# A change to a kernel

A Trainium2 kernel in raw Bass. Each change is traced through the code before it is run; then its result is given, and at the end why.

## The inputs

From the reference program:

~~~python
kernel_name = 'mk_flamingo_gated_d2_seqx_r4_8cd950'
~~~

The reference program's inputs, by name, type and shape:

~~~text
x: float32 [4, 1024, 256]
ctx_1024: float32 [4, 154, 256]
g_xattn: float32 [2]
g_ffn: float32 [2]
L0_xattn_gamma_media: float32 [256]
L0_xattn_beta_media: float32 [256]
L0_xattn_gamma_lat: float32 [256]
L0_xattn_beta_lat: float32 [256]
L0_xattn_Wq: float32 [256, 1024]
L0_xattn_bq: float32 [1024]
L0_xattn_Wkv: float32 [256, 2048]
L0_xattn_bkv: float32 [2048]
L0_xattn_Wo: float32 [1024, 256]
L0_xattn_bo: float32 [256]
L0_ffn_router_w: float32 [256, 64]
L0_ffn_router_b: float32 [64]
L0_ffn_w1: float32 [64, 256, 64]
L0_ffn_b1: float32 [64, 64]
L0_ffn_w2: float32 [64, 64, 256]
L0_ffn_b2: float32 [64, 256]
L0_ffn_sw1: float32 [2, 256, 512]
L0_ffn_sb1: float32 [2, 512]
L0_ffn_sw2: float32 [2, 512, 256]
L0_ffn_sb2: float32 [2, 256]
L1_xattn_Wq: float32 [256, 256]
L1_xattn_Wk: float32 [256, 256]
L1_xattn_Wv: float32 [256, 256]
L1_xattn_Wo: float32 [256, 256]
L1_xattn_bo: float32 [256]
L1_ffn_w1: float32 [1024, 256]
L1_ffn_conv_w: float32 [1024, 1, 3]
L1_ffn_conv_b: float32 [1024]
L1_ffn_w2: float32 [256, 1024]
~~~

## The kernel

This version passes the check below. Parts that the changes do not touch are left out, as marked.

~~~python
from contextlib import ExitStack
import numpy as np
import concourse.bass as bass
from concourse import mybir
F32 = mybir.dt.float32
F32R = mybir.dt.float32r
BF16 = mybir.dt.bfloat16
ACT = mybir.ActivationFunctionType
ALU = mybir.AluOpType
AX = mybir.AxisListType
P = 128
BATCH, SEQ, DIM = 4, 1024, 256
CTX = 154
TOKENS = BATCH * SEQ
TILES = TOKENS // P
KT = DIM // P
CH = 512
# ... lines 18 to 23 left out
        self.eng, self.sem, self.base, self.k, self.start, self.per = eng, sem, 0, 0, 0, 0
    def step(self, ins):
        ins.then_inc(self.sem, 1)
        self.k += 1
        return self.k
    def wait(self, k=None):
# ... lines 30 to 47 left out
R_BLK = -(-R_KV // P)
# ... lines 49 to 53 left out
def resample_stage(nc, xres, ident, A):
    with ExitStack() as ctx:
        def sb(name, shape, dt=F32):
            return ctx.enter_context(nc.sbuf_tensor("x0_" + name, shape, dt))
        def sem(name):
            return nc.alloc_semaphore("x0_" + name)
# ... lines 60 to 69 left out
        pth, ptl = sb("pth", [P, 2, R_BLK, 2 * P], F32R), sb("ptl", [P, 2, R_BLK, 2 * P], F32R)
# ... lines 71 to 82 left out
        ps = ctx.enter_context(nc.psum_tensor("x0_ps", [P, 8, CH], F32))
        scores = ps[:, 0:3, 0:SN]
        SFROM = (R_KV - SN, 0, SN)
        PORDER = ((2 * SN, R_KV, 0), (0, SN, SN - DUP), (SN, 2 * SN, 2 * SN - DUP))
        TURN, PV, JOB = 3, 5, 6
# ... lines 88 to 95 left out
        s_done, s_read, exp_done, turned, hi_done, lo_done = (
            sem(n) for n in ("s_done", "s_read", "exp_done", "turned", "hi_done", "lo_done"))
        pv_done, o_high, o_split, y_done, y_added = (sem(n) for n in ("pv_done", "o_high", "o_split", "y_done", "y_added"))
        block = ctx.enter_context(nc.Block())
        STEPS = 2 * TPB
# ... lines 101 to 110 left out
        NX, NF, NS, NV, NJ = len(XJOBS), 8, 5, 3, len(JOBS)
# ... lines 112 to 164 left out
        def _(sp):
# ... lines 166 to 209 left out
        def _(pool):
# ... lines 211 to 224 left out
            def low(n, m):
                f, h, l = split_parts(n, m)
                pool.wait_ge(job_high, n.split + m + 1)
                pool.tensor_tensor(l, f, h.bitcast(F32), ALU.subtract).then_inc(job_low, 1)
# ... lines 229 to 257 left out
        def _(act):
# ... lines 259 to 265 left out
            def job(n, m):
# ... lines 267 to 278 left out
                if kind == "v":
                    at = PORDER[m - NS][2]
# ... lines 281 to 288 left out
            def step(w, b, it, blag, jobs, norm):
                for n, m in jobs:
                    job(n, m)
                v = w - LAG
                if (blag is not None or v >= 0) and v < STEPS:
                    for g, (lo, hi) in enumerate(GRP):
                        act.wait_ge(turned, 3 * (STEPS * it + v) + g + 1 + 12)
                        act.activation(pth[:, (v // 2) % 2, lo:hi, (v % 2) * P:(v % 2 + 1) * P],
                                       ps[:, TURN + (v + g) % 2, 0:(hi - lo) * P].rearrange("p (n t) -> p n t", t=P),
                                       ACT.Copy).then_inc(hi_done, 1)
                if w < STEPS:
                    act.wait_ge(s_read, STEPS * it + w + 1 + 1)
                    act.activation(p[:, w % 4, DUP:DUP + R_KV], p[:, w % 4, DUP:DUP + R_KV], ACT.Exp, bias=nmx[:, w % 2:w % 2 + 1], scale=-1.0,
                                   accum_out=sums[:, w:w + 1]).then_inc(exp_done, 1)
                u = (w - LAG - 2) // 2
                if w % 2 == 0 and (blag is not None or u >= 0):
                    act.wait_ge(pv_done, UNITS * it + u + 1)
                    act.activation(oh[:, :], ps[:, PV, 0:2 * P], ACT.Copy).then_inc(o_high, 1)
# ... lines 307 to 311 left out
        def _(dve):
# ... lines 313 to 374 left out
            def lows(it, v, gs):
                for g in gs:
# ... lines 377 to 379 left out
                    dve.tensor_tensor(ptl[dst], ps[:, TURN + (v + g) % 2, 0:(hi - lo) * P].rearrange("p (n t) -> p n t", t=P),
                                      pth[dst].bitcast(F32), ALU.subtract).then_inc(lo_done, 1)
            def step(w, b, it, blag, jobs, norm):
# ... lines 383 to 386 left out
                behind = blag is not None
# ... lines 388 to 390 left out
                if w < STEPS:
                    W = STEPS * it + w
                    dve.wait_ge(s_done, W + 1)
                    dve.wait_ge(turned, 3 * W + 3)
# ... lines 395 to 399 left out
                if w % 2 == 0 and (behind or u >= 0):
                    dve.wait_ge(o_high, UNITS * it + u + 1)
                    dve.tensor_tensor(ol[:, :], ps[:, PV, 0:2 * P], oh[:, :].bitcast(F32), ALU.subtract).then_inc(o_split, 1)
                u = (w - LAG - 3) // 2
                if w % 2 == 1 and (behind or u >= 0):
# ... lines 405 to 408 left out
                    dve.tensor_scalar(rt[:, :], rt[:, :], tg[:, 0:1], None, ALU.mult).then_inc(rt_made, 1)
# ... lines 410 to 424 left out
        def _(pe):
            pe.sem_inc(y_done, UNITS)
            pe.sem_inc(turned, 12)
# ... lines 428 to 474 left out
            def turn(it, v, gs):
                V = STEPS * it + v
                for g in gs:
                    lo, hi = GRP[g]
                    if g == 0:
                        pe.wait_ge(exp_done, V + 1)
                    pe.wait_ge(lo_done, 3 * V + g + 1)
# ... lines 482 to 484 left out
                    last.then_inc(turned, 1)
            def score(it, w):
# ... lines 487 to 492 left out
                last.then_inc(s_done, 1)
            def values(it, u):
# ... lines 495 to 498 left out
                pe.wait_ge(lo_done, 6 * (U + 1) + 2)
# ... lines 500 to 516 left out
            def step(w, b, it, blag, jobs, norm):
                for n, m in jobs:
                    job(n, m)
                behind = blag is not None
                v = w - LAG
                if (behind or v >= 0) and v < STEPS:
                    turn(it, v, (0, 1))
                if w < STEPS:
                    if w % TPB == 0:
                        pe.wait_ge(job_low, 2 * NS * it + NX * (b + 1) + NS * (w // TPB + 1) + 2)
                    score(it, w)
                if (behind or v >= 0) and v < STEPS:
                    turn(it, v, (2,))
                u = (w - LAG - 2) // 2
                if w % 2 == 0 and (behind or u >= 0):
                    values(it, u)
                u = (w - LAG - 3) // 2
                if w % 2 == 1 and (behind or u >= 0):
                    project(it, u)
# ... lines 536 to 546 left out
def moe_stage(nc, xres, ident, A):
    with ExitStack() as ctx:
        def sb(name, shape, dt=F32):
            return ctx.enter_context(nc.sbuf_tensor("moe_" + name, shape, dt))
        def sem(name):
            return nc.alloc_semaphore("moe_" + name)
# ... lines 553 to 575 left out
        ps = ctx.enter_context(nc.psum_tensor("moe_ps", [P, 8, CH], F32))
        HID, REP, OUT, TURN = 0, 2, 4, 6
# ... lines 578 to 582 left out
        normed, turned, kept, routed, lg_kept, lg_turned, shifted, exped = (
            sem(n) for n in ("normed", "turned", "kept", "routed", "lg_kept", "lg_turned", "shifted", "exped"))
# ... lines 585 to 611 left out
        def _(sp):
            for dst, src in ((rw[:, :, :], A["L0_ffn_router_w"].rearrange("(k p) e -> p k e", p=P)),
# ... lines 614 to 620 left out
                with nc.allow_non_contiguous_dma(reason='small columns'):
                    sp.dma_start(dst, src).then_inc(d_const, 16)
            for g in range(GROUPS):
                if g:
                    sp.wait_ge(w_split, 2 * g)
                for k in range(KT):
                    if g:
                        e = slice(2 * GB * (g - 1), 2 * GB * g)
                        src = A["L0_ffn_w1"][e, k * P:(k + 1) * P, :]
                    else:
                        src = A["L0_ffn_sw1"][:, k * P:(k + 1) * P, :]
                    sp.dma_start(w1r[:, k, :].rearrange("p (e h) -> p e h", h=src.shape[2]),
                                 src.rearrange("e p h -> p e h")).then_inc(d_w, 16)
                if g:
                    src = A["L0_ffn_w2"][e].rearrange("(q e) h d -> (e h) q d", e=2)
                else:
                    src = A["L0_ffn_sw2"].rearrange("s (b p) d -> p (s b) d", p=P)
                sp.dma_start(w2r[:, :, :], src).then_inc(d_w, 16)
        @block.gpsimd
        def _(pool):
# ... lines 641 to 648 left out
            for g in range(GROUPS):
                with pool.Fori(0, CHUNKS // 2) as cc:
                    for j in range(2):
                        n = g * CHUNKS + 2 * cc + j
                        src = lnT[:, :, bass.ds((2 * cc + j) * CH, CH)]
                        pool.wait_ge(x_free, n + 1)
                        if g == 0:
                            pool.wait_ge(kept, 2 * (2 * cc + j) + 2)
                        pool.sem_inc(alone, 1)
                        pool.tensor_copy(xh[:, j, :, :], src).then_inc(x_high, 1)
                        pool.wait_ge(x_high, n + 1)
                        pool.sem_inc(alone, 1)
                        pool.tensor_tensor(xl[:, j, :, :], src, xh[:, j, :, :].bitcast(F32), ALU.subtract).then_inc(x_split, 1)
        @block.scalar
        def _(act):
# ... lines 664 to 670 left out
            def w_high(g, part):
# ... lines 672 to 676 left out
                act.activation(h[:, :, :], r[:, :, :], ACT.Copy).then_inc(w_highs, 1)
            act.wait_ge(pick_raw, 1)
            act.activation(pick[:, :, :], lnT[:, 0, :].rearrange("p (e h) -> p e h", h=EH), ACT.Copy).then_inc(pick_set, 1)
# ... lines 680 to 684 left out
            for c in range(CHUNKS):
                for k in range(KT):
                    act.wait_ge(turned, KT * c + k + 1)
                    act.activation(lnT[:, k, c * CH:(c + 1) * CH], ps[:, KT * (c % 4) + k, :], ACT.Copy).then_inc(kept, 1)
            for g in range(GROUPS):
# ... lines 690 to 697 left out
                def step(c, j, q, before):
                    n = g * CHUNKS + c
                    u = n * GB + q
                    act.wait_ge(hid_done, u + 1)
                    if g:
                        act.wait_ge(gate_done, u + 1 - R0)
                        dst, bias = sil, b1[:, (g - 1) * GB + q:(g - 1) * GB + q + 1]
                    else:
                        act.wait_ge(g_split, u + 1)
                        dst, bias = gf, sb1[:, q:q + 1]
                    act.activation(dst[:, q % 2, :], ps[:, HID + q % 2, :], ACT.Silu, bias=bias).then_inc(silu_done, 1)
                    if q == LAG - 1 and before:
                        keep_y(n - 1)
                    if g == 0 and q == 1:
                        act.wait_ge(routed, n + 1)
                        act.activation(lgT[:, :], ps[0:EXPERTS, REP, :], ACT.Copy).then_inc(lg_kept, 1)
                    if g == 0 and q == 4:
                        act.wait_ge(shifted, n + 1)
                        act.activation(pr[:, :, :], lg[:, :, :], ACT.Exp).then_inc(exped, 1)
                    if g == 0 and q == GB - 1:
                        act.wait_ge(cw_turned, n + 1)
                        act.activation(cwT[:, bass.ds(c * CH, CH)], ps[:, REP + 1, :], ACT.Copy).then_inc(cw_kept, 1)
# ... lines 720 to 726 left out
        def _(dve):
# ... lines 728 to 742 left out
            dve.tensor_scalar(tsb2[:, :], tsb2[:, :], tg[:, 0:1], None, ALU.mult).then_inc(consts, 1)
            own.link(dve.tensor_copy(b2h[:, :], b2r[:, :]))
            dve.tensor_tensor(b2l[:, :], b2r[:, :], b2h[:, :].bitcast(F32), ALU.subtract).then_inc(b2_split, 1)
            def w_low(g, part):
# ... lines 747 to 750 left out
                dve.tensor_tensor(l[:, :, :], r[:, :, :], h[:, :, :].bitcast(F32), ALU.subtract).then_inc(w_split, 1)
            dve.wait_ge(rooted, 1)
            newton_rsqrt(own, dve, var[:, :], root[:, :], rstd[:, :])
            for c in range(CHUNKS):
                if c >= 2:
                    dve.wait_ge(turned, KT * (c - 1))
                for t in range(TPC):
                    n = TPC * c + t
                    dve.tensor_scalar(xn[c % 2][:, t, :], xres[:, n, :], mv[:, n, 0:1], rstd[:, n:n + 1],
                                      ALU.subtract, ALU.mult).then_inc(normed, 1)
# ... lines 761 to 763 left out
            def route(c, part):
                own = Chain(dve, route_sem)
                own.base, own.k = ROUTE_STEPS * c, ROUTE_DONE[part]
                if part == 0:
# ... lines 768 to 771 left out
                    dve.tensor_tensor(lg[:, :, :], lg[:, :, :], over(s4[:, :]), ALU.subtract).then_inc(shifted, 1)
# ... lines 773 to 789 left out
                else:
# ... lines 791 to 794 left out
                    dve.tensor_tensor(cwp[:, :, 1, :], rep[:, :, :], cwp[:, :, 0, :].bitcast(F32), ALU.subtract).then_inc(cw_ready, 1)
# ... lines 796 to 800 left out
            for g in range(GROUPS):
                def step(c, j, q, before):
                    n = g * CHUNKS + c
                    u = n * GB + q
                    dve.wait_ge(silu_done, u + 1 + FREE)
                    if g:
                        dve.wait_ge(rep_done, u + 1 - R0)
                        dve.tensor_tensor(gf[:, q % 2, :], sil[:, q % 2, :], ps[:, REP + q % 2, :], ALU.mult).then_inc(gate_done, 1)
                        dve.wait_ge(gate_done, u + 1 - R0 + FREE)
                    dve.wait_ge(out_done, u + 1)
                    dve.tensor_copy(gh[:, q % 2, :], gf[:, q % 2, :]).then_inc(high_done, 1)
                    dve.wait_ge(high_done, u + 1)
                    dve.tensor_tensor(gl[:, q % 2, :], gf[:, q % 2, :], gh[:, q % 2, :].bitcast(F32),
                                      ALU.subtract).then_inc(g_split, 1)
                    if q == LAG + 1 and before:
                        add_y(n - 1, c - 1)
                    if g == 0 and 3 <= q < 7:
                        route(c, q - 3)
# ... lines 819 to 824 left out
        def _(pe):
# ... lines 826 to 828 left out
            for c in range(CHUNKS):
                pe.wait_ge(normed, TPC * (c + 1))
                if c >= 4:
                    pe.wait_ge(kept, KT * (c - 3))
                for k in range(KT):
                    for t in range(TPC):
                        last = pe.transpose(ps[:, KT * (c % 4) + k, t * P:(t + 1) * P], xn[c % 2][:, t, k * P:(k + 1) * P], ident[:, :])
                    last.then_inc(turned, 1)
            pe.wait_ge(kept, KT * CHUNKS)
# ... lines 838 to 907 left out
                def step(c, j, q, before):
                    n = g * CHUNKS + c
                    hidden(g, n, j, q, weights(c))
                    if g == 0 and q == 1:
                        logits(n, lnT[:, :, bass.ds(c * CH, CH)])
                    if g == 0 and q == 2:
                        turn_logits(n)
                    if q == LAG + 1 and before:
                        turn_y(n - 1)
                    if q >= LAG:
                        project(g, n, q - LAG, weights(c))
                    elif before:
                        project(g, n - 1, GB - LAG + q, None)
                    if g == 0 and q == GB - 1:
                        turn_weights(n)
# ... lines 923 to 926 left out
C_HEADS, C_DH = 16, 16
C_QH = 4
C_QUARTERS = C_HEADS // C_QH
C_QD = C_QH * C_DH
C_TAIL = 32
C_DUP = P + C_TAIL - CTX
C_DIAG = P + C_DH
C_NEG = -1.0e30
def ctx_attention_stage(nc, xres, ident, A):
    with ExitStack() as ctx:
        def sb(name, shape, dt=F32):
            return ctx.enter_context(nc.sbuf_tensor("x1_" + name, shape, dt))
        def sem(name):
            return nc.alloc_semaphore("x1_" + name)
        names = ("L1_xattn_Wq", "L1_xattn_Wk", "L1_xattn_Wv", "L1_xattn_Wo")
        Q = C_QUARTERS
        p = sb("p", [P, 2, 2, C_QH * CTX])
        wraw = p[:, :, :, :].rearrange("p a t j -> p (a t j)")[:, 0:4 * 2 * DIM].rearrange("p (w o d) -> p w o d", w=4, o=2)
        raw = sb("raw", [P, 2 * BATCH * DIM])
# ... lines 946 to 967 stand in the diff
        ones = sb("ones", [P, P])
# ... lines 969 to 976 stand in the diff
        st, mv = sb("st", [P, TILES, 6]), sb("mv", [P, TILES, 2])
        var, root, rstd = sb("var", [P, TILES]), sb("root", [P, TILES]), sb("rstd", [P, TILES])
        y = sb("y", [P, 2, DIM])
        xTh, xTl = sb("xTh", [P, KT, 2 * P], F32R), sb("xTl", [P, KT, 2 * P], F32R)
        pt = sb("pt", [P, 2, 2, C_QH * C_TAIL])
        nmx = sb("nmx", [P, 2, C_QH])
        of, rs = sb("of", [P, 2 * P]), sb("rs", [P, 2 * P])
        ps = ctx.enter_context(nc.psum_tensor("x1_ps", [P, 8, CH], F32))
        TURN, PV, WO = 4, 6, 7
        d_in, set_up, dve_own, pool_own = sem("d_in"), sem("set_up"), sem("dve_own"), sem("pool_own")
        pre_done, pre_hi, pre_lo = sem("pre_done"), sem("pre_hi"), sem("pre_lo")
# ... lines 988 to 995 stand in the diff
        tail_kept = sem("tail_kept")
        block = ctx.enter_context(nc.Block())
        CPB = TPB // 2
        STEPS = CPB * Q
# ... lines 1000 to 1006 stand in the diff
            with eng.Fori(0, BATCH - 1) as b:
                for w in range(LOOP, STEPS):
                    step(b, w, True, True)
                for w in range(LOOP):
                    step(b + 1, w, True, True)
            for w in range(LOOP, END):
                step(BATCH - 1, w, True, False)
        def behind(w, lag, period, before):
            v = w - lag
            return v // period if v % period == 0 and v < STEPS and (before or v >= 0) else None
        NJOB = 20
        def job_out(n, src):
            if n == 1:
                dup = src[:, 0:2 * DIM].rearrange("p (a d) -> p a d", d=C_QD).unsqueeze(2).broadcast_to([P, KT * Q, 2, C_QD])
                return (dup, *(t.rearrange("p k (g r d) -> p (k g) r d", r=2, d=C_QD) for t in (wkh, wkl)))
            if n < 4:
                return src[:, 0:2 * DIM], wh[n][:, :, :].rearrange("p k d -> p (k d)"), wl[n][:, :, :].rearrange("p k d -> p (k d)")
            if n < 8:
                k, b = (n % 4) // 2, 2 * (n % 2)
                return (src[:, 0:2 * CTX], *(t[:, k, b:b + 2, :].rearrange("p b j -> p (b j)") for t in (cth, ctl)))
# ... lines 1027 to 1034 stand in the diff
            if j < 2:
                return ps[:, turn_bank(v, j), 0:C_QH * P].rearrange("p (n t) -> p n t", t=P)
            return ps[:, turn_bank(v, j), 0:2 * P]
        def turn_dst(t, v, j):
            return t[:, v % 2, 0:C_QH, j * P:(j + 1) * P] if j < 2 else t[:, v % 2, C_QH, :]
        @block.sync
        def _(sp):
# ... lines 1042 to 1044 left out
            sp.dma_start(ctxB, A["ctx_1024"][:, P:CTX, :].rearrange("b j d -> j b d")).then_inc(d_in, 16)
# ... lines 1046 to 1049 left out
        @block.gpsimd
        def _(pool):
            own = Chain(pool, pool_own)
            own.step(pool.memset(ones[:, :], 1.0))
# ... lines 1054 to 1061 stand in the diff
            own.link(pool.affine_select(out=hmask2[:, :], in_=hmask2[:, :], compare_op=ALU.is_ge, fill=0.0, base=C_DH - 1,
                                        pattern=[[C_DH, 2 * C_QH]], channel_multiplier=-1))
            own.step(pool.tensor_tensor(hmask[:, :], hmask2[:, 0:C_QH], hmask2[:, C_QH:2 * C_QH], ALU.add))
            own.wait()
            own.step(pool.affine_select(out=hlow[:, 0, :], in_=hmask[:, :], compare_op=ALU.is_ge, fill=0.0, base=C_QD - 1,
                                        pattern=[[0, C_QH]], channel_multiplier=-1))
            own.step(pool.affine_select(out=hlow[:, 1, :], in_=hmask[:, :], compare_op=ALU.is_ge, fill=0.0, base=-C_QD,
                                        pattern=[[0, C_QH]], channel_multiplier=1))
            own.link(pool.affine_select(out=tmask[:, :, :], in_=tmask[:, :, :], compare_op=ALU.is_ge, fill=0.0, base=-C_DUP,
                                        pattern=[[-C_TAIL, C_QH], [0, C_DH]], channel_multiplier=1))
            own.link(pool.affine_select(out=tmask[:, :, :], in_=tmask[:, :, :], compare_op=ALU.is_ge, fill=0.0, base=C_TAIL - 1,
                                        pattern=[[C_TAIL, C_QH], [0, C_DH]], channel_multiplier=-1))
            own.link(pool.affine_select(out=cm[:, :, :, :], in_=cm[:, :, :, :], compare_op=ALU.is_ge, fill=C_NEG, base=0,
                                        pattern=[[P, 2], [0, 2], [-1, CTX]], channel_multiplier=1))
            own.step(pool.tensor_copy(causal[:, :, :, :], cm[:, :, :, :]))
# ... lines 1077 to 1085 stand in the diff
            pool.wait_ge(pre_lo, NJOB)
            def spread_k(b, g):
                for s, d, m in ((kTh, kkh, hmask[:, :]), (kTl, kkl, hlow[:, g % 2, :])):
                    pool.tensor_tensor(d[:, g, :, :], s[:, g, bass.ds(b, 1), :].bitcast(F32).broadcast_to([P, C_QH, CTX]),
# ... lines 1090 to 1102 stand in the diff
                pool.sem_inc(alone_pool, 1)
                tail = p[:, w % 2, :, :].rearrange("p t (h j) -> p t h j", j=CTX)[:, :, :, CTX - C_TAIL:CTX]
                pool.tensor_copy(pt[:, w % 2, :, :].rearrange("p t (h j) -> p t h j", j=C_TAIL), tail).then_inc(tail_kept, 1)
            def step(b, w, before, after):
                u = behind(w, 4, 2, before)
                if u is not None:
                    U, S, i = TPB * b + u, CPB * b + u // 2, (u // 2) % 2
                    pool.wait_ge(o_recip, U + 1)
                    pool.sem_inc(alone_pool, 1)
                    pool.wait_ge(o_read, U + 1 + O0)
                    pool.sem_inc(alone_pool, 1)
                    pool.tensor_tensor(of[:, :], of[:, :], rs[:, :], ALU.mult).then_inc(o_normed, 1)
                    pool.wait_ge(wo_done, S - 1 + WO0)
                    pool.sem_inc(alone_pool, 1)
                    pool.wait_ge(o_normed, U + 1)
                    pool.sem_inc(alone_pool, 1)
                    pool.tensor_copy(oh[:, i, u % 2, :], of[:, :]).then_inc(o_high, 1)
                    pool.wait_ge(o_high, U + 1)
                    pool.sem_inc(alone_pool, 1)
                    pool.tensor_tensor(ol[:, i, u % 2, :], of[:, :], oh[:, i, u % 2, :].bitcast(F32), ALU.subtract).then_inc(o_split, 1)
                if w < STEPS:
                    keep_tail(b, w)
                if STEPS - Q <= w < STEPS and after:
                    g = w - (STEPS - Q)
                    pool.wait_ge(s_done, 2 * (STEPS * b + w) + 2)
                    pool.sem_inc(alone_pool, 1)
                    spread_k(b + 1, g)
                if w == STEPS - 1 and after:
                    pool.wait_ge(pv_done, STEPS * (b + 1) - Q + 1)
                    pool.sem_inc(alone_pool, 1)
                    spread_v(b + 1, 0)
                if w < Q - 1 and before:
                    pool.wait_ge(pv_done, STEPS * b - Q + w + 2)
                    pool.sem_inc(alone_pool, 1)
                    spread_v(b, w + 1)
# ... lines 1138 to 1140 left out
            steps(pool, step)
        @block.scalar
        def _(act):
            act.sem_inc(exp_done, EXP0)
            act.wait_ge(d_in, 16 * ND)
            act.activation(tg[:, :], tg[:, :], ACT.Tanh).then_inc(tanhed, 1)
            for n in range(NJOB):
                src, h, _ = job_out(n, ps[:, n % 8, :])
                act.wait_ge(pre_done, n + 1)
                act.activation(h, src, ACT.Copy).then_inc(pre_hi, 1)
                if n == 9:
                    for t, c in zip(tails, (cth, ctl)):
                        for k in range(KT):
                            src = c[:, k, :, CTX - C_TAIL:CTX].bitcast(F32).unsqueeze(2).broadcast_to([P, BATCH, P // C_TAIL, C_TAIL])
                            act.activation(t[:, k, :, :, :], src, ACT.Copy).then_inc(tails_set, 1)
            act.wait_ge(stats, 1)
            act.activation(root[:, :], var[:, :], ACT.Sqrt).then_inc(rooted, 1)
            def x_part(C):
                act.wait_ge(x_turned, C + 1)
                act.activation(xTh[:, :, :].rearrange("p k t -> p (k t)"), ps[:, WO, :], ACT.Copy).then_inc(x_hi, 1)
            def q_part(C, slot):
                act.wait_ge(q_done, C + 1)
                for e in range(2):
                    r = slice(C_QD * e, C_QD * (e + 1))
# ... lines 1165 to 1175 stand in the diff
                act.wait_ge(max_made, 2 * W + t + 1)
                for h in range(C_QH):
                    last = act.activation(p[:, w % 2, t, h * CTX:(h + 1) * CTX],
                                          ps[:, 2 * t + h // 2, (h % 2) * CTX:(h % 2 + 1) * CTX], ACT.Exp, bias=nmx[:, t, h:h + 1])
                last.then_inc(exp_done, 1)
            def keep(b, u):
                U = TPB * b + u
                act.wait_ge(o_split, U + SPLIT0)
                act.wait_ge(pv_done, 2 * U + 2)
                act.activation(rs[0:C_QD, :], ps[C_QD:P, PV, 0:2 * P], ACT.Copy)
                act.activation(rs[C_QD:P, :], ps[0:C_QD, PV, 2 * P:4 * P], ACT.Copy).then_inc(sums_read, 1)
# ... lines 1187 to 1196 stand in the diff
                    q_part(CPB * b + w // 4 + 1, (w // 4 + 1) % 2)
                if w < STEPS:
                    exponent(b, w, 1)
                u = behind(w, 3, 2, before)
# ... lines 1201 to 1214 stand in the diff
            for t in range(TILES):
                own.step(dve.bn_stats(st[:, t, :], xres[:, t, :]))
# ... lines 1217 to 1222 stand in the diff
                    for t in range(TILES):
                        own.step(dve.bn_aggr(mv[:, t, :], st[:, t, :]))
                    own.wait()
                    dve.tensor_scalar(var[:, :], mv[:, :, 1], EPS, None, ALU.add).then_inc(stats, 1)
                    dve.wait_ge(d_in, 16 * ND)
                    own.link(dve.tensor_copy(boh[:, :], bor[:, :]))
                    dve.tensor_tensor(bol[:, :], bor[:, :], boh[:, :].bitcast(F32), ALU.subtract).then_inc(ready, 1)
# ... lines 1230 to 1238 left out
            def x_part(C):
                dve.wait_ge(x_hi, C + 1)
                dve.tensor_tensor(xTl[:, :, :].rearrange("p k t -> p (k t)"), ps[:, WO, :],
                                  xTh[:, :, :].bitcast(F32).rearrange("p k t -> p (k t)"), ALU.subtract).then_inc(x_lo, 1)
            def q_part(C, slot):
                dve.wait_ge(q_high, C + 1)
                for e in range(2):
                    r, o = slice(C_QD * e, C_QD * (e + 1)), slice(C_QD * (1 - e), C_QD * (2 - e))
                    last = dve.scalar_tensor_tensor(qA[o, slot, :, :].rearrange("p (h e) t -> p h e t", e=2)[:, :, e, :],
                                                    ps[r, WO, :].rearrange("p (h t) -> p h t", h=2), float(C_DH) ** -0.5,
# ... lines 1249 to 1275 stand in the diff
                    q_part(CPB * b + w // 4 + 1, (w // 4 + 1) % 2)
                if w % 4 == 2 and w < STEPS and (after or w + 6 < STEPS):
                    normalise(CPB * b + (w + 6) // 4)
                c = behind(w, PROJECT + 1, 4, before)
                if c is not None:
                    S = CPB * b + c
                    dve.wait_ge(wo_done, S + 1 + WO0)
                    part = xres[:, bass.ds(2 * S, 2), :].rearrange("p t d -> p (t d)")
                    dve.scalar_tensor_tensor(part, ps[:, WO, :], tg[:, 0:1], part, ALU.mult, ALU.add).then_inc(x_added, 1)
# ... lines 1285 to 1290 left out
        def _(pe):
            pe.sem_inc(turned, TURN0)
            pe.sem_inc(wo_done, WO0)
            pe.wait_ge(d_in, 16 * ND)
            for n in range(NJOB):
                if n >= 8:
                    pe.wait_ge(pre_lo, n - 7)
# ... lines 1298 to 1308 left out
                elif n < 16:
                    if n == 8:
                        pe.wait_ge(pre_lo, 8)
# ... lines 1312 to 1330 left out
                last.then_inc(pre_done, 1)
            pe.wait_ge(ready, 1)
            pe.wait_ge(pre_lo, NJOB)
            pe.wait_ge(set_up, 1)
            def turn(b, v, j):
                if v is None:
                    return
                V = STEPS * b + v
                if j < 2:
# ... lines 1340 to 1346 stand in the diff
                        last = pe.transpose(bank[:, n * P:(n + 1) * P], p[:, v % 2, j, n * CTX:n * CTX + P], ident[:, :])
                else:
                    for t in range(2):
                        last = pe.transpose(bank[:, t * P:(t + 1) * P], pt[:, v % 2, t, :], ident[:, :])
                last.then_inc(turned, 1)
            def score(b, w, t):
                W, c, g = STEPS * b + w, w // 4, w % 4
                if t == 0 and c == 0:
                    pe.wait_ge(k_set, 2 * (Q * b + g) + 2)
                if t == 0 and g == 0:
                    pe.wait_ge(q_split, CPB * b + c + 1)
                pe.wait_ge(exp_done, 2 * W + t - 1 + EXP0)
# ... lines 1359 to 1365 left out
                last.then_inc(s_done, 1)
            def values(b, v, part):
                if v is None:
                    return
# ... lines 1370 to 1384 stand in the diff
                S = CPB * b + c
                pe.wait_ge(o_split, 2 * (S + 1) + SPLIT0)
                pe.wait_ge(x_added, S + CPB)
                if more:
# ... lines 1389 to 1416 left out
            def step(b, w, before, after):
                if w < STEPS:
                    score(b, w, 0)
                turn(b, behind(w, 1, 1, before), 1)
                values(b, behind(w, 2, 1, before), 0)
                if w < STEPS:
                    score(b, w, 1)
                turn(b, behind(w, 1, 1, before), 2)
                values(b, behind(w, 2, 1, before), 1)
                if w < STEPS:
                    turn(b, w, 0)
                if w % 4 == 0 and w < STEPS and (after or w + 4 < STEPS):
                    query(CPB * b + w // 4 + 1)
                c = behind(w, PROJECT, 4, before)
                if c is not None:
                    project(b, c, after or w < LOOP)
                if w % 4 == 3 and w < STEPS and (after or w + 5 < STEPS):
                    x_turn(CPB * b + (w + 5) // 4)
# ... lines 1435 to 1443 left out
def ffn_stage(nc, xres, ident, A):
    with ExitStack() as ctx:
        def sb(name, shape, dt=F32):
            return ctx.enter_context(nc.sbuf_tensor("ffn_" + name, shape, dt))
        def sem(name):
            return nc.alloc_semaphore("ffn_" + name)
# ... lines 1450 to 1471 left out
        ps = ctx.enter_context(nc.psum_tensor("ffn_ps", [P, 8, CH], F32))
# ... lines 1473 to 1497 left out
        def _(sp):
# ... lines 1499 to 1505 left out
        def _(pool):
# ... lines 1507 to 1511 left out
            with pool.Fori(0, BATCH) as b:
                pool.wait_ge(d1_made, b + 1)
                pool.sem_inc(alone_pool, 1)
                pool.tensor_tensor(diag[:, :, :], ident[:, :].unsqueeze(1).broadcast_to([P, TPB, P]),
                                   d1[:, :].unsqueeze(2).broadcast_to([P, TPB, P]), ALU.mult).then_inc(diag_set, 1)
        @block.scalar
        def _(act):
# ... lines 1519 to 1522 left out
            for i, dst in enumerate((w1T, w2T)):
                n = dst.shape[1] // 2 if i else 1
                for k in range(2):
                    act.wait_ge(w_turned, 2 * i + k + 1)
                    act.activation(dst[:, k * n:(k + 1) * n, :].rearrange("p k h -> p (k h)"), half[k], ACT.Copy).then_inc(w_kept, 1)
            def quantise(b):
                for k in range(KT):
                    act.wait_ge(y_turned, KT * b + k + 1)
                    act.activation(yT[:, k, :], half[k], ACT.Copy).then_inc(y_kept, 1)
                act.wait_ge(rsc_done, b + 1)
                act.activation(rsc[:, :], scales, ACT.Copy).then_inc(rsc_kept, 1)
# ... lines 1534 to 1546 left out
            def output(b, between):
                if between:
                    between()
                for t in range(TPB + 1):
                    n = TPB * b + t
                    if t < TPB:
# ... lines 1553 to 1555 left out
                        act.activation(u[:, t % 2, :], wide[t % 2], ACT.Copy, scale=sc2[:, t:t + 1]).then_inc(t_read, 1)
                    if t:
                        act.wait_ge(r2_turned, n)
                        act.activation(r2T[:, (t - 1) % 2, :, :].rearrange("p b t -> p (b t)"), half[(t - 1) % 2], ACT.Copy).then_inc(r2_kept, 1)
            batches(act, quantise, hidden, output)
        @block.vector
        def _(dve):
# ... lines 1563 to 1577 left out
            for i, (w, wq) in enumerate(((w1, w1q), (w2, w2q))):
                own.link(dve.tensor_scalar(w[:, :, :], w[:, :, :], wsc[:, i:i + 1], 1.0, ALU.mult, ALU.min))
                own.link(dve.tensor_scalar(w[:, :, :], w[:, :, :], -1.0, MAGIC, ALU.max, ALU.add))
                dve.tensor_scalar(wq[:, :, :], w[:, :, :], MAGIC, None, ALU.subtract).then_inc(w_quant, 1)
# ... lines 1582 to 1591 left out
            def quantise(b):
# ... lines 1593 to 1603 left out
                dve.tensor_scalar(d1[:, :], d1[:, :], winv[:, 0:1], None, ALU.mult).then_inc(d1_made, 1)
# ... lines 1605 to 1609 left out
                dve.tensor_scalar(yq[:, :, :], y[:, :, :], MAGIC, None, ALU.subtract).then_inc(y_quant, 1)
            def hidden(b):
                def scale(q):
                    dve.wait_ge(hid_done, HB * b + q + 1)
                    dve.tensor_tensor(hb[q % 2][:, 1:SEQ + 1], wide[q % 2], rsc[:, :], ALU.mult).then_inc(h_done, 1)
                dve.wait_ge(rsc_kept, b + 1)
                scale(0)
                for q in range(HB):
# ... lines 1618 to 1621 left out
                    dve.scalar_tensor_tensor(a, hb[q % 2][:, 0:SEQ], conv_w[:, q, 0:1], a, ALU.mult, ALU.add).then_inc(b_own, 1)
                    dve.wait_ge(b_own, HB * b + q + 1)
                    dve.scalar_tensor_tensor(a, hb[q % 2][:, 2:SEQ + 2], conv_w[:, q, 2:3], a, ALU.mult, ALU.add).then_inc(conv_done, 1)
                    if q + 2 < HB:
                        dve.wait_ge(conv_done, HB * b + q + 1)
            def output(b, between):
# ... lines 1628 to 1630 left out
                def scale(t, part):
# ... lines 1632 to 1644 left out
                    else:
                        own.wait()
                        dve.tensor_scalar(sc2[:, c], sc2[:, c], QMAX, None, ALU.mult).then_inc(sc_done, 1)
                for part in range(4):
                    scale(0, part)
                for t in range(TPB + 2):
# ... lines 1651 to 1656 left out
                    if t < TPB:
# ... lines 1658 to 1660 left out
                        dve.tensor_scalar(r2[:, t % 2, :], u[:, t % 2, :], MAGIC, MAGIC, ALU.add, ALU.subtract).then_inc(r2_done, 1)
                    scale(t + 1, 2)
                    scale(t + 1, 3)
                    if t >= 2:
                        dve.wait_ge(out_done, n - 1)
                        part = xres[:, bass.ds(n - 2, 1), :].rearrange("p a d -> p (a d)")
                        dve.scalar_tensor_tensor(part, outp[t % 2], d2[:, t - 2:t - 1], part, ALU.mult, ALU.add).then_inc(out_added, 1)
# ... lines 1668 to 1670 left out
        def _(pe):
# ... lines 1672 to 1742 left out
def flamingo_program(nc, A, out):
    with ExitStack() as ctx:
# ... lines 1745 to 1747 left out
        with nc.Block() as block:
            @block.gpsimd
            def _(pool):
# ... lines 1751 to 1759 left out
        with nc.Block() as block:
            @block.sync
            def _(sp):
                sp.dma_start(out.rearrange("b (t p) d -> p (b t) d", p=P), xres[:, :, :]).then_inc(stored, 16)
                sp.wait_ge(stored, 16)
def kernel(**inputs):
# ... lines 1766 to 1769 left out
    for name, value in inputs.items():
        a = np.ascontiguousarray(value)
        arrays[f"in_{name}_dram"] = a
        A[name] = nc.dram_tensor(f"in_{name}_dram", a.shape, mybir.dt.from_np(a.dtype), kind="ExternalInput").ap()
# ... lines 1774 to 1777 left out
~~~

## The check

Each version is built for the chip and then run in the instruction-level simulator with its race detector on. The run must end, and the outputs must be finite and agree with the reference within bounds. A version can fail by a data race, a semaphore race, a deadlock, NaN or inf, wrong values, a read of memory that it has not written, or a refusal by the build. The simulator fills memory that was never written with NaN and refuses most reads of bytes that still belong to an earlier tile.

## Change 1, to the kernel above

~~~diff
--- before.py
+++ after.py
@@ -946,22 +946,22 @@
         ctxA = raw[:, 0:BATCH * DIM].rearrange("p (b d) -> p b d", b=BATCH)
         ctxB = raw[0:CTX - P, BATCH * DIM:2 * BATCH * DIM].rearrange("p (b d) -> p b d", b=BATCH)
         NBLK = C_QH + 1
-        pth, ptl = sb("pth", [P, 2, NBLK, 2 * P], F32R), sb("ptl", [P, 2, NBLK, 2 * P], F32R)
+        pT = sb("pT", [P, 2, NBLK, 2 * P])
+        early_h, early_l = sb("early_h", [P, 1, 1, KT * (BATCH * CTX + 2 * DIM)], F32R), sb("early_l", [P, 1, 1, KT * (BATCH * CTX + 2 * DIM)], F32R)
         qA = sb("qA", [P, 2, Q, 2 * P], F32R)
         oh, ol = sb("oh", [P, 2, 2, 2 * P], F32R), sb("ol", [P, 2, 2, 2 * P], F32R)
         def early(t, at, shape):
             flat = t[:, :, :, :].rearrange("p a n c -> p (a n c)")[:, at:at + int(np.prod(shape))]
             names = " ".join("abcd"[:len(shape)])
             return flat.rearrange(f"p ({names}) -> p {names}", **dict(zip("abcd", shape)))
-        cth, ctl = (early(t, 0, (KT, BATCH, CTX)) for t in (pth, ptl))
-        wkh, wkl = (early(t, KT * BATCH * CTX, (KT, 2 * DIM)) for t in (pth, ptl))
+        cth, ctl = (early(t, 0, (KT, BATCH, CTX)) for t in (early_h, early_l))
+        wkh, wkl = (early(t, KT * BATCH * CTX, (KT, 2 * DIM)) for t in (early_h, early_l))
         wvh, wvl = (early(t, 0, (KT, DIM)) for t in (oh, ol))
         tails = [early(qA, i * KT * BATCH * P, (KT, BATCH, P // C_TAIL, C_TAIL)) for i in range(2)]
         wh = [sb("wqh", [P, KT, DIM], F32R), wkh, wvh, sb("woh", [P, KT, DIM], F32R)]
         wl = [sb("wql", [P, KT, DIM], F32R), wkl, wvl, sb("wol", [P, KT, DIM], F32R)]
         kTh, kTl = sb("kTh", [P, Q, BATCH, CTX], F32R), sb("kTl", [P, Q, BATCH, CTX], F32R)
-        vAh, vAl = sb("vAh", [P, BATCH, DIM], F32R), sb("vAl", [P, BATCH, DIM], F32R)
-        vBh, vBl = sb("vBh", [P, BATCH, DIM], F32R), sb("vBl", [P, BATCH, DIM], F32R)
+        vA, vB = sb("vA", [P, BATCH, DIM]), sb("vB", [P, BATCH, DIM])
         hmask2, hmask = sb("hmask2", [P, 2 * C_QH]), sb("hmask", [P, C_QH])
         hlow = sb("hlow", [P, 2, C_QH])
         tmask = sb("tmask", [P, C_QH, C_DH])
@@ -969,8 +969,7 @@
         cm = sb("cm", [P, 2, 2, CTX])
         causal, identr = sb("causal", [P, 2, 2, CTX], F32R), sb("identr", [P, P], F32R)
         kkh, kkl = sb("kkh", [P, Q, C_QH, CTX], F32R), sb("kkl", [P, Q, C_QH, CTX], F32R)
-        vah, val = sb("vah", [P, Q, C_QH * C_DIAG], F32R), sb("val", [P, Q, C_QH * C_DIAG], F32R)
-        vbh, vbl = sb("vbh", [P, Q, P], F32R), sb("vbl", [P, Q, P], F32R)
+        va, vb = sb("va", [P, Q, C_QH * C_DIAG]), sb("vb", [P, Q, P])
         bor = sb("bor", [1, DIM])
         boh, bol, one1 = sb("boh", [1, DIM], F32R), sb("bol", [1, DIM], F32R), sb("one1", [1, P], F32R)
         tg = sb("tg", [P, 1])
@@ -988,8 +987,8 @@
         tanhed, stats, rooted, ready = sem("tanhed"), sem("stats"), sem("rooted"), sem("ready")
         y_ready, x_turned, x_hi, x_lo = sem("y_ready"), sem("x_turned"), sem("x_hi"), sem("x_lo")
         q_done, q_high, q_split, k_set, v_set = (sem(n) for n in ("q_done", "q_high", "q_split", "k_set", "v_set"))
-        s_done, max_made, exp_done, turned, hi_done, lo_done = (
-            sem(n) for n in ("s_done", "max_made", "exp_done", "turned", "hi_done", "lo_done"))
+        s_done, max_made, exp_done, turned, a_kept, d_kept = (
+            sem(n) for n in ("s_done", "max_made", "exp_done", "turned", "a_kept", "d_kept"))
         pv_done, sums_read, o_read, o_recip, o_normed, o_high, o_split = (
             sem(n) for n in ("pv_done", "sums_read", "o_read", "o_recip", "o_normed", "o_high", "o_split"))
         wo_done, x_added, tails_set, alone_pool = sem("wo_done"), sem("x_added"), sem("tails_set"), sem("alone_pool")
@@ -1000,7 +999,7 @@
         PROJECT = 9
         LOOP = PROJECT + 1
         END = STEPS - Q + LOOP + 1
-        EXP0, TURN0, LO0, O0, SPLIT0, WO0 = 2, 12, 2, 1, 1, 2
+        EXP0, TURN0, D0, O0, SPLIT0, WO0 = 2, 12, 2, 1, 1, 2
         def steps(eng, step):
             for w in range(LOOP):
                 step(0, w, False, True)
@@ -1027,8 +1026,8 @@
             if n < 16:
                 g, b = (n - 8) // 2, 2 * (n % 2)
                 return (src[:, 0:2 * CTX], *(t[:, g, b:b + 2, :].rearrange("p b j -> p (b j)") for t in (kTh, kTl)))
-            h, l = (vAh, vAl) if n < 18 else (vBh, vBl)
-            return (src[:, 0:2 * DIM], *(t[:, 2 * (n % 2):2 * (n % 2) + 2, :].rearrange("p b d -> p (b d)") for t in (h, l)))
+            t = vA if n < 18 else vB
+            return src[:, 0:2 * DIM], t[:, 2 * (n % 2):2 * (n % 2) + 2, :].rearrange("p b d -> p (b d)"), None
         def turn_bank(v, j):
             return TURN + (v + j) % 2
         def turn_src(v, j):
@@ -1054,8 +1053,8 @@
             own.step(pool.memset(hmask2[:, :], 1.0))
             own.step(pool.memset(tmask[:, :, :], 1.0))
             own.step(pool.memset(cm[:, :, :, :], 0.0))
-            for t in (vah, val, vbh, vbl):
-                own.step(pool.memset(t[:, :, :].bitcast(F32), 0.0))
+            for t in (va, vb):
+                own.step(pool.memset(t[:, :, :], 0.0))
             own.wait()
             own.link(pool.affine_select(out=hmask2[:, :], in_=hmask2[:, :], compare_op=ALU.is_ge, fill=0.0, base=0,
                                         pattern=[[-C_DH, 2 * C_QH]], channel_multiplier=1))
@@ -1077,9 +1076,9 @@
             own.step(pool.tensor_copy(identr[:, :], ident[:, :]))
             for g in range(Q):
                 at = C_QD * (1 - g % 2)
-                own.step(pool.tensor_copy(vah[:, g, :].rearrange("p (h c) -> p h c", c=C_DIAG)[:, :, at:at + C_DH],
+                own.step(pool.tensor_copy(va[:, g, :].rearrange("p (h c) -> p h c", c=C_DIAG)[:, :, at:at + C_DH],
                                           ones[:, 0:C_QD].rearrange("p (h c) -> p h c", c=C_DH)))
-                own.step(pool.tensor_copy(vbh[:, g, at:at + C_QD], tmask[:, :, :].rearrange("p h d -> p (h d)")))
+                own.step(pool.tensor_copy(vb[:, g, at:at + C_QD], tmask[:, :, :].rearrange("p h d -> p (h d)")))
             pool.tensor_copy(one1[:, :], ones[0:1, :]).then_inc(set_up, 1)
             own.wait()
             pool.wait_ge(set_up, 1)
@@ -1090,13 +1089,11 @@
                                        m.unsqueeze(2).broadcast_to([P, C_QH, CTX]), ALU.mult).then_inc(k_set, 1)
             def spread_v(b, g):
                 at = C_QD * (g % 2)
-                for s, d in ((vAh, vah), (vAl, val)):
-                    pool.tensor_copy(d[:, g, :].rearrange("p (h c) -> p h c", c=C_DIAG)[:, :, at:at + C_DH],
-                                     s[:, bass.ds(b, 1), g * C_QD:(g + 1) * C_QD].bitcast(F32).rearrange("p a (h c) -> p (a h) c", c=C_DH)
-                                     ).then_inc(v_set, 1)
-                for s, d in ((vBh, vbh), (vBl, vbl)):
-                    pool.tensor_tensor(d[:, g, at:at + C_QD], s[:, bass.ds(b, 1), g * C_QD:(g + 1) * C_QD].bitcast(F32).rearrange("p a c -> p (a c)"),
-                                       tmask[:, :, :].rearrange("p h d -> p (h d)"), ALU.mult).then_inc(v_set, 1)
+                pool.tensor_copy(va[:, g, :].rearrange("p (h c) -> p h c", c=C_DIAG)[:, :, at:at + C_DH],
+                                 vA[:, bass.ds(b, 1), g * C_QD:(g + 1) * C_QD].rearrange("p a (h c) -> p (a h) c", c=C_DH)
+                                 ).then_inc(v_set, 1)
+                pool.tensor_tensor(vb[:, g, at:at + C_QD], vB[:, bass.ds(b, 1), g * C_QD:(g + 1) * C_QD].rearrange("p a c -> p (a c)"),
+                                   tmask[:, :, :].rearrange("p h d -> p (h d)"), ALU.mult).then_inc(v_set, 1)
             def keep_tail(b, w):
                 W = STEPS * b + w
                 pool.wait_ge(exp_done, 2 * W + 2 + EXP0)
@@ -1165,11 +1162,9 @@
                     last = act.activation(qA[r, slot, :, :].rearrange("p (h e) t -> p h e t", e=2)[:, :, e, :],
                                           ps[r, WO, :].rearrange("p (h t) -> p h t", h=2), ACT.Copy, scale=float(C_DH) ** -0.5)
                 last.then_inc(q_high, 1)
-            def high(b, v, j):
-                if v is None:
-                    return
-                act.wait_ge(turned, 3 * (STEPS * b + v) + j + 1 + TURN0)
-                act.activation(turn_dst(pth, v, j), turn_src(v, j), ACT.Copy).then_inc(hi_done, 1)
+            def kept(b, w):
+                act.wait_ge(turned, 3 * (STEPS * b + w) + 1 + TURN0)
+                act.activation(turn_dst(pT, w, 0), turn_src(w, 0), ACT.Copy).then_inc(a_kept, 1)
             def exponent(b, w, t):
                 W = STEPS * b + w
                 act.wait_ge(turned, 3 * W - 3 + TURN0)
@@ -1187,10 +1182,8 @@
                 act.activation(of[0:C_QD, :], ps[0:C_QD, PV, 0:2 * P], ACT.Copy)
                 act.activation(of[C_QD:P, :], ps[C_QD:P, PV, 2 * P:4 * P], ACT.Copy).then_inc(o_read, 1)
             def step(b, w, before, after):
-                high(b, behind(w, 1, 1, before), 1)
                 if w < STEPS:
                     exponent(b, w, 0)
-                high(b, behind(w, 1, 1, before), 2)
                 if w % 4 == 0 and w < STEPS and (after or w + 4 < STEPS):
                     x_part(CPB * b + w // 4 + 1)
                 if w % 4 == 1 and w < STEPS and (after or w + 3 < STEPS):
@@ -1201,14 +1194,14 @@
                 if u is not None:
                     keep(b, u)
                 if w < STEPS:
-                    high(b, w, 0)
+                    kept(b, w)
             x_part(0)
             q_part(0, 0)
             steps(act, step)
         @block.vector
         def _(dve):
             own = Chain(dve, dve_own)
-            dve.sem_inc(lo_done, LO0)
+            dve.sem_inc(d_kept, D0)
             dve.sem_inc(o_read, O0)
             dve.sem_inc(o_split, SPLIT0)
             dve.sem_inc(x_added, CPB)
@@ -1217,6 +1210,9 @@
             for n in range(NJOB):
                 src, h, l = job_out(n, ps[:, n % 8, :])
                 dve.wait_ge(pre_hi, n + 1)
+                if l is None:
+                    dve.sem_inc(pre_lo, 1)
+                    continue
                 dve.tensor_tensor(l, src, h.bitcast(F32), ALU.subtract).then_inc(pre_lo, 1)
                 if n == 7:
                     own.wait()
@@ -1249,27 +1245,26 @@
                                                     qA[r, slot, :, :].bitcast(F32).rearrange("p (h e) t -> p h e t", e=2)[:, :, e, :],
                                                     ALU.mult, ALU.subtract)
                 last.then_inc(q_split, 1)
-            def low(b, v, j):
+            def kept(b, v, j):
                 if v is None:
                     return
-                dve.wait_ge(hi_done, 3 * (STEPS * b + v) + j + 1)
-                dve.tensor_tensor(turn_dst(ptl, v, j), turn_src(v, j), turn_dst(pth, v, j).bitcast(F32), ALU.subtract).then_inc(lo_done, 1)
+                dve.wait_ge(turned, 3 * (STEPS * b + v) + j + 1 + TURN0)
+                dve.tensor_copy(turn_dst(pT, v, j), turn_src(v, j)).then_inc(d_kept, 1)
             def maximum(b, w, t):
                 dve.wait_ge(s_done, 2 * (STEPS * b + w) + t + 1)
                 dve.tensor_reduce(nmx[:, t, :], ps[:, 2 * t:2 * t + 2, 0:2 * CTX].rearrange("p n (h j) -> p n h j", j=CTX),
                                   AX.X, ALU.max, negate=True).then_inc(max_made, 1)
             def step(b, w, before, after):
-                low(b, behind(w, 1, 1, before), 0)
                 if w < STEPS:
                     maximum(b, w, 0)
-                low(b, behind(w, 1, 1, before), 1)
+                kept(b, behind(w, 1, 1, before), 1)
                 u = behind(w, 4, 2, before)
                 if u is not None:
                     dve.wait_ge(sums_read, TPB * b + u + 1)
                     dve.reciprocal(rs[:, :], rs[:, :]).then_inc(o_recip, 1)
                 if w < STEPS:
                     maximum(b, w, 1)
-                low(b, behind(w, 1, 1, before), 2)
+                kept(b, behind(w, 1, 1, before), 2)
                 if w % 4 == 0 and w < STEPS and (after or w + 4 < STEPS):
                     x_part(CPB * b + w // 4 + 1)
                 if w % 4 == 1 and w < STEPS and (after or w + 3 < STEPS):
@@ -1340,7 +1335,10 @@
                     pe.wait_ge(exp_done, 2 * V + j + 1 + EXP0)
                 else:
                     pe.wait_ge(tail_kept, V + 1)
-                pe.wait_ge(lo_done, 3 * V + j - 1 + LO0)
+                if j < 2:
+                    pe.wait_ge(d_kept, 2 * V - 1 + j + D0)
+                else:
+                    pe.wait_ge(a_kept, V + 1)
                 bank = ps[:, turn_bank(v, j), :]
                 if j < 2:
                     for n in range(C_QH):
@@ -1370,15 +1368,14 @@
                 V, g = STEPS * b + v, v % 4
                 if part == 0:
                     if 0 <= v < Q:
-                        pe.wait_ge(v_set, 4 * (Q * b + g) + 4)
+                        pe.wait_ge(v_set, 2 * (Q * b + g) + 2)
                     if v % 2 == 0:
                         pe.wait_ge(o_read, TPB * b + v // 2 + O0)
-                    pe.wait_ge(lo_done, 3 * V + 3 + LO0)
+                    pe.wait_ge(a_kept, V + 1)
+                    pe.wait_ge(d_kept, 2 * V + 2 + D0)
                 for n in range(2) if part == 0 else range(2, NBLK):
-                    high, low = (vah[:, g, n * P:(n + 1) * P], val[:, g, n * P:(n + 1) * P]) if n < C_QH else (vbh[:, g, :], vbl[:, g, :])
-                    for i, (s, x) in enumerate(((high, pth), (high, ptl), (low, pth))):
-                        last = pe.matmul(ps[:, PV, (v % 2) * 2 * P:(v % 2 + 1) * 2 * P], s, x[:, v % 2, n, :],
-                                         start=(n == 0 and i == 0), stop=(n == NBLK - 1 and i == 2))
+                    stat = va[:, g, n * P:(n + 1) * P] if n < C_QH else vb[:, g, :]
+                    last = pe.matmul(ps[:, PV, (v % 2) * 2 * P:(v % 2 + 1) * 2 * P], stat, pT[:, v % 2, n, :], start=(n == 0), stop=(n == NBLK - 1))
                 if part == 1:
                     last.then_inc(pv_done, 1)
             def project(b, c, more):
~~~

### Trace

1. Hunks in order.
- Buffers: `pth, ptl` (F32R) become `pT` (F32, [P,2,5,256]). `early_h, early_l` are new. `vAh..vBl` become `vA, vB`, and `vah..vbl` become `va, vb`, all F32.
- Semaphores: `hi_done, lo_done` become `a_kept, d_kept`, and `LO0` becomes `D0` = 2.
- `job_out` for n >= 16 returns `None` as the low part.
- Pool: two memsets fewer, `va`/`vb` set up, and `spread_v` increments `v_set` twice instead of four times.
- ACT: `high` for three parts becomes `kept` for part 0 only.
- DVE: `sem_inc(pre_lo, 1)` where the low is `None`; `low` becomes `kept` for parts 1 and 2.
- PE: `turn` waits on `d_kept`/`a_kept`. `values` waits on both and does one F32 matmul per block.

2. Space. Old p-transposes 2 x 10240 = 20480 B; new `pT` 10240 + 2 x 9024 = 28288 B, so +7808. `vA/vB`: 16384 to 8192 B. `va/vb`: 2 x 9216 + 2 x 2048 = 22528 to 11264 B. The net is a shrink of 11648 B per partition, so space closes.

3. Early views. `cth` takes 2*4*154 = 1232 elements from 0, and `wkh` takes 2*512 = 1024 from 1232, ending at 2256. The new buffer holds 2*(616+512) = 2256, exact. Its four dimensions fit `t[:, :, :, :]` and "p a n c". These views no longer share bytes with the transposed weights, so that old hazard is gone.

4. Transpose banks. `turn_bank` is 4 + (v+j)%2. PE issues (v,0) at the end of step v, and (v,1), (v,2) in step v+1. With s = 3V+j, the bank alternates with s, so turn s needs the evacuation of s-2.
- j=0 needs (V-1,1). `d_kept` then stands at 2 + 2(V-1) + 1 = 2V+1; the wait is 2V-1+0+2 = 2V+1.
- j=1 needs (V-1,2), value 2+2V; the wait is 2V-1+1+2 = 2V+2.
- j=2 needs (V,0), on ACT; the wait is `a_kept` >= V+1.
At V=0 the waits are 1 and 2, met by `dve.sem_inc(d_kept, D0)`. At V=15: 31 and 32, with (14,1) giving 31 and (14,2) giving 32. At V=16, the next batch's w=0, (V-1,1) is handled with b+1 and v=-1: `turned` >= 3*(16-1)+1+1+12, bank (-1+1)%2 = 0, the same as v=15, and slot -1%2 = 1. It matches.

5. Can ACT and DVE touch one transpose bank together? ACT reads (v,0) in bank v%2. DVE reading (v-1,1) in that bank must finish before PE turns (v,0), by `d_kept`. (v-1,2) lies in the other bank, and (v,1) too. (v,2) is turned only after `a_kept` V+1. This closes.

6. Overwrite of `pT`. ACT writes slot w%2 after `turned` for (w,0). PE's step order is values(w-2,0), score, turn(w-1,2), values(w-2,1), turn(w,0). The Trainium skill (TensorE page) says matmuls start and complete in program order, so that increment follows the last read of the slot. DVE's parts come later still. The three parts write disjoint areas: columns 0:128 and 128:256 of blocks 0-3, then block 4.

7. Reading `pT`. `values` waits `a_kept` >= V+1 and `d_kept` >= 2V+2+2. DVE's (V,2) increment gives 2+2V+2, and ACT's (V,0) gives V+1. All five blocks are written. Part 1 follows part 0 on the same queue.

8. Deadlock? In step w, PE's score(w,0) lets DVE do maximum(w,0), and ACT exponent(w,0). turn(w-1,1) needs `exp_done` of (w-1,1) and `d_kept` of (w-2,2), both from step w-1. values(w-2,0) needs step w-1 work. score(w,1) follows; DVE maximum(w,1) follows kept(w-1,1), already turned. turn(w-1,2) needs `a_kept` W, from ACT's step w-1, and `tail_kept` W. turn(w,0) needs exponent(w,0) and kept(w-1,1). ACT's closing `kept(b, w)` waits only for turn(w,0); `keep` before it wants `pv_done` from values(w-2,1), also earlier on PE. In the drain, w=16 gives DVE v=15 while ACT adds nothing, and its (15,0) was done at w=15. No cycle.

9. Did a removed wait order something else? `nmx`: maximum(w+1,0) follows score(w+1,0), which waits `exp_done` 2W-1+EXP0 with W=w+1, that is, exponent(w,0). `p` and `pt`: exponent waits `turned` >= 3W-3+TURN0, which is turn(w-2,2), and that turn waited on `tail_kept`. Neither rested on `lo_done`.

10. `v_set`. Two increments per (b,g), PE waiting 2*(Q*b+g)+2. The loop's order is spread_v(b+1,0) at w=15, then g=1,2,3 at w=0,1,2, consecutive. Batch 0's first call is in lines not printed in full. The reuse waits on `pv_done` are untouched. `va` ones sit at 64*(1-g%2) and values at 64*(g%2), disjoint; the zero fill comes before an `own.wait()`, and a second stands before the spreads.

11. Who writes `vA`, `vB`? ACT jobs 16-19, two batches each, `pre_hi` on completion. DVE waits `pre_hi` >= n+1 before `sem_inc(pre_lo, 1)`. Pool waits `pre_lo` >= 20, which needs every increment, so job 19's write is covered. PE waits 20 as well before scores reuse the banks.

12. Is the new `sem_inc` a semaphore race? The skill's PSUM page warns that a sequencer instruction does not wait for earlier engine work to complete. The increment for n=16 could thus land before the low of job 15 completes. PE waits on `pre_lo` >= n-7: 10, 11, 12 for n=17, 18, 19. Count 10 could in principle be nine lows plus the early increment, with low 9 still reading bank 1. That needs lows 9 to 15 all queued and unfinished while PE runs job 16 and ACT copies it. PE waits at least 9 before job 16, and ACT's copy of 16 must also end first. In an ordinary run, DVE trails ACT by about one job, so low 9 has long finished. All increments come from one engine in program order. Whether a checker separates sequencer increments from engine completions there is not stated; this stays a residual risk rather than a shown failure.

13. Operands. F32 stationary `va[:, g, n*128:(n+1)*128]`: the row is 4*144 = 576 wide and n=3 ends at 512, inside. Moving is [P,256] F32, output 256 fp32 in half of bank PV. Both operands are F32, with `start` at n=0 and `stop` at n=4. Starting the odd half clears the bank's bits, but the even group is finished by then. The low-part products vanish because the F32 operands keep the full value. ACT and DVE write 4-byte SBUF data from PSUM; Pool touches only SBUF.

14. Weighing: counts, banks, slots and space all agree. The riskiest new access is ACT and DVE writing `pT[:, v % 2]` directly after `turned`; it is closed by turn(w,0) standing after values(w-2,1) on PE. The one open doubt is the `pre_lo` increment by the sequencer, a possible C. The forecast is a pass.

Verdict before the run: it passes the check (chance of passing: 77 in 100).

### Result

The version failed with a semaphore race.

~~~text
SemaphoreRace: DVE (I-18350) increments semaphore 186:x1_pre_lo from 16 to 17 and is not ordered after PE (I-19294)'s wait for it >= 10, which can be met by DVE (I-18336) (incremented it to 10) and also by this update: on hardware the wait may pass after either.
~~~

## Trying a fix

Step 12 found this doubt: `dve.sem_inc(pre_lo, 1)` at n=16 is the update from 16 to 17, and PE's `n - 7` wait for 10 belongs to job 17. The increment must follow completion of the counted lows, so DVE must first wait for its own count n.

~~~diff
--- before.py
+++ after.py
@@ -1212,4 +1212,5 @@
                 dve.wait_ge(pre_hi, n + 1)
                 if l is None:
+                    dve.wait_ge(pre_lo, n)
                     dve.sem_inc(pre_lo, 1)
                     continue
~~~

At n=16 the new wait needs all sixteen lows complete, so the increment to 17 follows the one to 10 that PE counts. The waits for 17, 18 and 19 are met by the preceding increments, and the total stays 20. The lows are already issued, so no cycle arises, and no space is added. The remaining risk is a fault hidden in the loop's new `a_kept` and `d_kept` handshakes, though their printed counts agree. Chance of passing: 88 in 100.

The patched version passed the check.

The run confirms that `dve.wait_ge(pre_lo, n)` removes the race under this check and that no second fault shows; the patched version was not run on a chip. It cures the fault: the update from 16 to 17 now follows completion of every low that PE counts. It gives up DVE's freedom to run ahead of low 15 at job 16, and at jobs 17 to 19 it orders nothing further. The count n is more than the rule needs: for the printed waits of 10, 11 and 12, a wait for 12 at job 16 would already put the bare increments after the increments that PE counts. The change itself stays whole.

## Why change 1 failed

The deciding rule is that an increment left out of a wait's count, if it can also meet that wait in place of one it counted, must be ordered after that wait or after the increments it counted. The Trainium skill's PSUM page adds that a sequencer increment waits for earlier engine instructions to be dispatched, not completed. In the passing kernel job 16 was a real `tensor_tensor` with `then_inc`, behind low 9 on VectorE's strict FIFO.

By the skill pages a chip may be exposed too: lows 9 to 15 are seven instructions, within VectorE's queue of 8. How often low 9 would be late was not run.

The trace in hindsight. Step 12 found the doubt, then discounted it. It wrote "In an ordinary run, DVE trails ACT by about one job, so low 9 has long finished", which assumes a speed where an ordering edge was needed. It also wrote "All increments come from one engine in program order", which gives no such edge by the page it had just cited: for a sequencer increment behind earlier engine instructions, program order covers their issue, not their completion.

The step named lows 9 to 15 as possibly outstanding, but never compared those seven with the queue of 8.

Step 14 carried the doubt along and still forecast a pass. Step 11 holds, since a wait for 20 needs every increment, but waits below the total do not share that protection. The patched version supplies the missing edge with one wait. The counts of steps 2, 4, 7 and 10 hold.

To carry over. When a datapath instruction's `then_inc` becomes a bare `sem_inc` on a shared counter, check every wait below the final total. If such a wait does not count the bare increment but can also be met by it in place of one it counts, and that increment is ordered neither after the wait nor after the completion of the instructions whose increments the wait counts, it is a race, whatever the usual timing.
